# A change to a kernel

A Trainium2 kernel in raw Bass. Each change is traced through the code before it is run; then its result is given, and at the end why.

## The inputs

The reference program's inputs, by name, type and shape:

~~~text
x: float32 [8, 128, 128]
cond_1024: float32 [8, 128]
fside_Bx1x1024x16_0: float32 [8, 1, 128, 16]
L0_cond_router_W: float32 [256, 8]
L0_cond_router_bias: float32 [8]
L0_cond_w1: float32 [128, 256]
L0_cond_w3: float32 [128, 256]
L0_cond_w2: float32 [256, 128]
L0_cond_W1e: float32 [8, 128, 128]
L0_cond_W2e: float32 [8, 128, 128]
L0_ffn_router_w: float32 [8, 128]
L0_ffn_w1: float32 [128, 1536]
L0_ffn_w2: float32 [1536, 128]
L1_cond_W_z: float32 [128, 128]
L1_cond_U_z: float32 [128, 128]
L1_cond_C_z: float32 [128, 128]
L1_cond_b_z: float32 [128]
L1_cond_W_r: float32 [128, 128]
L1_cond_U_r: float32 [128, 128]
L1_cond_C_r: float32 [128, 128]
L1_cond_b_r: float32 [128]
L1_cond_W: float32 [128, 128]
L1_cond_U: float32 [128, 128]
L1_cond_C: float32 [128, 128]
L1_cond_b: float32 [128]
L1_ffn_W1: float32 [8, 128, 512]
L1_ffn_b1: float32 [8, 512]
L1_ffn_W2: float32 [8, 512, 128]
L1_ffn_b2: float32 [8, 128]
L1_ffn_gate_w: float32 [128, 8]
L1_ffn_gate_b: float32 [8]
L1_ffn_temperature: float32 []
L2_cond_W: float32 [128, 128]
L2_cond_fc_bias: float32 [128]
L2_ffn_gate_w: float32 [128, 8]
L2_ffn_gate_b: float32 [8]
L2_ffn_w1: float32 [8, 128, 512]
L2_ffn_b1: float32 [8, 512]
L2_ffn_w2: float32 [8, 512, 128]
L2_ffn_b2: float32 [8, 128]
L3_cond_Wx: float32 [128, 128]
L3_cond_Wh: float32 [128, 128]
L3_cond_b: float32 [128]
L3_ffn_P_w: float32 [64, 128]
L3_ffn_U1: float32 [12, 64]
L3_ffn_U2: float32 [12, 64]
L3_ffn_U3: float32 [12, 64]
L3_ffn_W1: float32 [12, 512, 128]
L3_ffn_W2: float32 [12, 128, 512]
L3_ffn_b2: float32 [12, 128]
~~~

## The kernel

This version passes the check below. Parts that the changes do not touch are left out, as marked.

~~~python
from contextlib import ExitStack
import concourse.bass as bass
from concourse import mybir
F32 = mybir.dt.float32
F32R = mybir.dt.float32r
ALU = mybir.AluOpType
ACT = mybir.ActivationFunctionType
AX = mybir.AxisListType
P = 128
B, T, D = 8, 128, 128
CT = 32
CHUNKS = T // CT
N = CT * B
TILES = N // P
E = 8
E3 = 12
NR3 = 3
F = 512
Q = F // P
# ... lines 20 to 36 left out
def layer_units(stream, k, first=0, last=LU):
# ... lines 38 to 47 left out
SIG_SLOT = [AT["C", 5, k] + 5 for k in range(CHUNKS)]
SIG_SLOT[2] = AT["C", 5, CHUNKS - 1] + 1
SIG_LATE = SIG_SLOT[1]
GELU_AGAIN = AT["F", 5, 1]
W1_SLOTS = [AT[stream, i, k] for k in (1, 2) for stream, i in zip("AAABBB", (7, 10, 13, 6, 7, 10))]
# ... lines 53 to 59 stand in the diff
    return u[0] in "CF" and u[:2] != ("C", 0) or u[0] in "AB" and u[1] in SET_ENDS
DOWNS = [n for n, u in enumerate(UNITS) if fills_y(u)]
# ... lines 62 to 73 left out
    return [2 * (n - C3), 2 * (n - C3) + 1] if C3 <= n < C3 + CT else []
L3_SCORE, L3_DW = [C3 + CT // 2 + i for i in (0, 8)]
W2_SLOTS = [C3 + CT // 2 + i for i in (-4, -3, -2, -1, 6, 7, 8, 9, 10, 11, 12, 13)]
POOL_FIRST = [0, 1, 2, 4]
W2_LATE = 6
B2_STEP = 12
L3_WIDE = 8
AHEAD = [C3 + CT - 3 + j for j in range(E3 // 2)]
def x_early(n):
    stream, i, k = unit(n)
# ... lines 84 to 91 stand in the diff
    names += [("zp", unit(n - 3)[2])] if unit(n - 3)[:2] == ("A", LU - 1) else []
    names += [("mid", 3)] if n == MID_SLOT + 4 else []
# ... lines 94 to 106 left out
def m_of(*name):
    return M_PRO + X.index(name)
# ... lines 109 to 111 left out
def routed(l, k):
    return 2 * k + l + 1 + ((l, k) == (1, CHUNKS - 1))
def at(start, n):
    return slice(start, start + n)
def made_by_act(n):
    return sum(stream in "FAB" or stream == "C" and i > 1 for stream, i, c in UNITS[:n + 1])
class OwnOrder:
    def __init__(self, engine, sem):
        self.engine, self.sem, self.n = engine, sem, 0
# ... lines 121 to 124 left out
def adaln_ffn_program(nc, a, out):
    with ExitStack() as ctx:
        def sb(name, shape, dtype=F32, scope=ctx):
            return scope.enter_context(nc.sbuf_tensor(name, shape, dtype))
        def parts(name, shape):
            return sb(name + "_hi", shape, F32R), sb(name + "_lo", shape, F32R)
        def psum(name):
            return ctx.enter_context(nc.psum_tensor(name, [P, 512], F32))
        def sem(name):
            return ctx.enter_context(nc.semaphore(name))
        ident = sb("ident", [P, P])
        sel_pair = sb("sel_pair", [P, N], F32R)
        rank_mask = sb("rank_mask", [P, B])
        earlier = sb("earlier", [P, E3, E3])
# ... lines 139 to 145 stand in the diff
        l3_b2 = sb("l3_b2", [P, D])
        condT = sb("condT", [D, B])
        bc = sb("bc", [P, 3 * E + 1])
        inv_temp = sb("inv_temp", [P, 1])
        b1T = sb("b1T", [P, 2 * E * Q])
# ... lines 151 to 161 left out
        product = sb("product", [P, 2 * N])
# ... lines 163 to 166 left out
        x1 = sb("x1", [P, T * B])
# ... lines 168 to 186 left out
        with ExitStack() as raw:
            stage = sb("stage", [P, E3 * F], scope=raw)
            l3_up_turned = sb("l3_up_turned", [P, E3, F], scope=raw)
# ... lines 190 to 208 left out
        with ExitStack() as early:
            l0_up = sb("l0_up", [P, E, P], scope=early)
            l0_dn = sb("l0_dn", [P, E, D], scope=early)
            l0_w13 = sb("l0_w13", [P, 2, 2 * P], scope=early)
            l0_w2 = sb("l0_w2", [P, 2, D], scope=early)
# ... lines 214 to 220 stand in the diff
            gru_w = sb("gru_w", [P, 3, D], scope=early)
            gru_u = sb("gru_u", [P, 3, D], scope=early)
            pair_bias = sb("pair_bias", [40, 4 * D], scope=early)
            gru_c = sb("gru_c", [P, 3 * D], scope=early)
            l0f_rw_in = sb("l0f_rw_in", [E, D], scope=early)
# ... lines 226 to 246 left out
        gap = sb("gap", [P, NG])
        table = sb("table", [P, 1])
# ... lines 249 to 255 stand in the diff
        mix2 = sb("mix2", [P, TILES, E3])
        top = sb("top", [P, E])
# ... lines 258 to 266 stand in the diff
            return t[:, :, :].rearrange("p e n -> p (e n)")
        def mix_places(l, c):
# ... lines 269 to 277 left out
        def mix_of(l, c, e, experts):
            for place, n in mix_places(l, c):
                if e < n:
                    return place.rearrange("p (i e t) -> p e i t", i=TILES, e=n)[:, at(e, experts), :, :]
                e -= n
# ... lines 283 to 288 left out
        Y = [psum("Y0"), psum("Y1")]
# ... lines 290 to 297 left out
        ld_bias, third_ready = sem("ld_bias"), sem("third_ready")
# ... lines 299 to 302 left out
        y_full, y_free = sem("y_full"), sem("y_free")
        m_full, m_free = sem("m_full"), sem("m_free")
        e_full, ga_full, gd_full = sem("e_full"), sem("ga_full"), sem("gd_full")
        l3_hid = sem("l3_hid")
        set_up = sem("set_up")
        l0_sig, silu_done = sem("l0_sig"), sem("silu_done")
# ... lines 309 to 315 stand in the diff
        mix_loaded = [sem(f"mix_loaded_{group}") for group in range(3)]
        summed = (sem("l1_summed"), sem("l2_summed"))
# ... lines 318 to 324 stand in the diff
        relu_done = sem("relu_done")
        rnn_pre, rnn_h = sem("rnn_pre"), sem("rnn_h")
# ... lines 327 to 339 left out
        small_loads = [
# ... lines 341 to 344 left out
            (cond_pair[32:40, :], a["cond_1024"]),
            (pair_bias[:, 0:D], a["L1_cond_b_z"].unsqueeze(0).to_broadcast([40, D])),
            (pair_bias[:, D:2 * D], a["L1_cond_b_r"].unsqueeze(0).to_broadcast([40, D])),
            (pair_bias[:, 2 * D:3 * D], a["L1_cond_b"].unsqueeze(0).to_broadcast([40, D])),
            (pair_bias[:, 3 * D:], a["L2_cond_fc_bias"].unsqueeze(0).to_broadcast([40, D])),
# ... lines 350 to 356 stand in the diff
            (l3_u_in[0:E3, :], a["L3_ffn_U1"]),
            (l3_u_in[E3:2 * E3, :], a["L3_ffn_U2"]),
            (l3_u_in[2 * E3:, :], a["L3_ffn_U3"]),
        ]
        late_loads = [(gru_w[:, g, :], a["L1_cond_W" + suffix]) for g, suffix in enumerate(("_z", "_r", ""))]
        late_loads += [(gru_u[:, g, :], a["L1_cond_U" + suffix]) for g, suffix in enumerate(("_z", "_r", ""))]
        late_loads += [
            (gate_w[:, 0, :], a["L1_ffn_gate_w"]),
            (gate_w[:, 1, :], a["L2_ffn_gate_w"]),
            (rnn_b[:, :], a["L3_cond_b"].unsqueeze(1)),
# ... lines 367 to 377 stand in the diff
        def bank_of(*name):
            return M[m_of(*name) % 2]
        block = ctx.enter_context(nc.Block())
        @block.sync
        def _(sp):
            x_by_step = a["x"].rearrange("b t d -> t b d")
            sp.dma_start(x_in[0:CT, :, :], x_by_step[0:CT, :, :]).then_inc(ld_x[0], 16)
            sp.dma_start(x_in[CT:T, :, :], x_by_step[CT:T, :, :]).then_inc(ld_x[1], 16)
            for dst, src in first_loads:
                sp.dma_start(dst, src).then_inc(ld_first, 16)
            sp.dma_start(l0_up[:, :, :], a["L0_cond_W1e"].rearrange("e c h -> c e h")).then_inc(ld_l0, 16)
            sp.dma_start(l0_w2[:, :, :], a["L0_cond_w2"].rearrange("(q p) d -> p q d", p=P)).then_inc(ld_l0, 16)
            sp.dma_start(l0_dn[:, :, :], a["L0_cond_W2e"].rearrange("e h c -> h e c")).then_inc(ld_l0, 16)
            sp.dma_start(l0f_up[:, :], a["L0_ffn_w1"]).then_inc(ld_l0f, 16)
# ... lines 392 to 398 stand in the diff
                sp.dma_start(dst, src).then_inc(ld_bias, 16)
            def load_pair(slot, to, source, pair, signal):
                sp.wait_ge(u_full, slot)
                sp.dma_start(to, source[:, at(2 * pair, 2)]).then_inc(signal, 16)
# ... lines 403 to 413 left out
            for b in range(W1_LOADS):
                sp.wait_ge(u_full, PACE[4] + 3 * b)
                sp.dma_start(stage[at(b * 32, 32), :].rearrange("p (j d) -> p j d", d=32),
                             a["L3_ffn_W1"].rearrange("e (j p) d -> p (e j) d", p=32)[:, :, at(b * 32, 32)]).then_inc(ld_w1, 16)
            def store_mix(l, c):
                done = MIXES.index((l, c)) + 1
                sp.wait_ge(mix_ready, done)
# ... lines 421 to 423 left out
            def load_mix(l, c, pieces=range(E)):
                done = MIXES.index((l, c)) + 1
                sp.wait_ge(mix_stored, 16 * (P // 32) * done)
                e = 0
                for piece, (place, experts) in enumerate(mix_places(l, c)):
                    if piece in pieces:
                        sp.dma_start(place.rearrange("p (i n) -> p i n", i=TILES),
                                     dmix[done - 1, :, at(e, experts), :].rearrange("i e n -> i (e n)").unsqueeze(0)
                                     .to_broadcast([P, TILES, experts * P])).then_inc(mix_loaded[min(piece, 2)], 16)
                    e += experts
            def load_w2(third, first):
                for b in range(W2_LOADS):
                    sp.wait_ge(u_full, first + b)
# ... lines 437 to 445 left out
            def store_spread(c):
                sp.wait_ge(comb_ready, 2 * CHUNKS + c + (c > 0))
# ... lines 448 to 450 left out
            def load_spread(c):
                sp.wait_ge(dw_stored, 16 * (P // 32) * (c + 1))
                if c:
                    sp.wait_ge(weighted_full, c * (E3 // 2))
                else:
                    sp.wait_ge(summed[0], CHUNKS)
                    sp.wait_ge(summed[1], CHUNKS - 1)
                sp.dma_start(l3_bc[:, :, :].rearrange("p e n -> p (e n)"),
                             dw1[c, :, :, :].rearrange("i e n -> (i e n)").unsqueeze(0).to_broadcast([P, N * E3])).then_inc(dw_loaded, 16)
# ... lines 460 to 464 left out
            for c in range(CHUNKS):
# ... lines 466 to 468 left out
                for i in range(TILES):
                    last = (c, i) == (CHUNKS - 1, TILES - 1)
                    sp.wait_ge(y_free, Y0_L3 + c * Y_L3 + (i + 1) * E3 // 4 + last)
# ... lines 472 to 474 left out
            sp.wait_ge(out_done, (CHUNKS * B - P // CT // 2) * 16)
            sp.wait_ge(out_last, P // CT // 2 * 16)
        @block.gpsimd
        def _(pool):
            own = OwnOrder(pool, pool_own)
# ... lines 480 to 488 stand in the diff
            own(pool.memset(earlier[:, :, :], 1.0))
            pool.memset(ones_row[:, :], 1.0).then_inc(consts, 1)
            own(pool.memset(sel_pair[:, :].bitcast(F32), 0.0))
            pool.memset(pair_w[:, :].bitcast(F32), 0.0).then_inc(zeros, 1)
# ... lines 493 to 510 left out
            def add(out, in0, in1):
# ... lines 512 to 516 left out
            own(nc.gpsimd.tensor_tensor(out=least, in0=least, in1=earlier[:, 0:E, 0:E].unsqueeze(1).to_broadcast([P, g, E, E]),
                                        op=ALU.mult))
            own(nc.gpsimd.tensor_tensor(out=both, in0=least, in1=least.rearrange("p g a b -> p g b a"), op=ALU.subtract))
            own(add(least[:, :, :, 0:4], both[:, :, :, 0:4], both[:, :, :, 4:8]))
# ... lines 521 to 527 stand in the diff
                                    op=ALU.subtract).then_inc(pair_ready, 1)
            pool.wait_ge(pair_ready, 1)
            pool.wait_ge(ld_late, 16 * LATE)
            nc.gpsimd.tensor_scalar(gru_u[:, 2, :], gru_u[:, 2, :], 0.5, None, ALU.mult).then_inc(gru_scaled, 1)
            pool.wait_ge(gru_scaled, 1)
            def gru_keep_of(step):
                h = h_states[:, at((step - 1) % CT * B, B)]
                if step:
                    pool.wait_ge(gru_h, step)
                pool.wait_ge(gru_gates, 2 * step + 2)
# ... lines 538 to 557 stand in the diff
            def scaled_low(c, j):
                pool.wait_ge(scaled_hi, c * (E3 // 2) + j + 1)
# ... lines 560 to 562 left out
                nc.gpsimd.tensor_tensor(out=scaled[1][:, 2 * j:2 * j + 2, :].rearrange("p e n -> p (e n)"),
                                        in0=source[:, j % 2, :],
                                        in1=scaled[0][:, 2 * j:2 * j + 2, :].rearrange("p e n -> p (e n)"),
                                        op=ALU.subtract).then_inc(scaled_all, 1)
            def hidden_low(c, half):
                pool.wait_ge(l3_hid_hi, 2 * c + half + 1)
                nc.gpsimd.tensor_tensor(out=hid3[1][:, half, :], in0=gated[:, half, :], in1=hid3[0][:, half, :],
                                        op=ALU.subtract).then_inc(l3_hid_all, 1)
# ... lines 571 to 580 left out
        def _(sc):
# ... lines 582 to 588 left out
            sc.wait_ge(zeros, 1)
            load_small(small_loads[:9])
            def sigmoid_c():
                sc.wait_ge(m_free, M_PRO)
                nc.scalar.activation(sig_a[:, 0:T * B // P * E], score[:, 0:T * B // P * E], ACT.Sigmoid).then_inc(l0_sig, 1)
            def mid_copies(n):
                if n == MID_SLOT + 1:
                    m = bank_of("mid", 0)
                    sc.wait_ge(m_full, m_of("mid", 0) + 1)
                    nc.scalar.activation(l2_uT[:, :], m[:, 0:P], ACT.Copy)
                    nc.scalar.activation(l2_wT[:, :], m[:, P:2 * P], ACT.Copy).then_inc(m_free, 1)
                if n == MID_SLOT + 2:
                    m = bank_of("mid", 2)
# ... lines 602 to 607 stand in the diff
                    sc.wait_ge(m_free, m_of("mid", 3))
                    nc.scalar.activation(l3_sT[:, :], bank_of("mid", 3)[:, 0:NR3 * E3], ACT.Copy).then_inc(m_free, 1)
# ... lines 610 to 643 left out
            def sigmoid_l0(n):
                if n in SIG_SLOT:
                    sc.wait_ge(m_free, m_of("logits", SIG_SLOT.index(n)) + 1)
# ... lines 647 to 663 left out
            def scaled_first_high(j):
                sc.wait_ge(weighted_full, j + 1)
                sc.wait_ge(u_full, AT["B", 2 * j + 1, CHUNKS - 1] + 1)
                nc.scalar.activation(scaled[0][:, 2 * j:2 * j + 2, :].rearrange("p e n -> p (e n)"), l3_weighted[:, j % 2, :],
                                     ACT.Copy).then_inc(scaled_hi, 1)
# ... lines 669 to 763 left out
        def _(dve):
            own = OwnOrder(dve, dve_own)
            v = nc.vector
            def tt(out, in0, in1, op):
                return v.tensor_tensor(out=out, in0=in0, in1=in1, op=op)
# ... lines 769 to 772 left out
            def stt(out, in0, scalar, in1, op0, op1):
                return v.scalar_tensor_tensor(out=out, in0=in0, scalar=scalar, in1=in1, op0=op0, op1=op1)
            def grp(t, g, n):
                return t[:, 0:g * n].rearrange("p (g n) -> p g n", g=g)
            def over(t, g, n):
                return t[:, 0:g].unsqueeze(2).to_broadcast([P, g, n])
            def by_tile(bank):
# ... lines 780 to 838 left out
            def split_l1(step):
# ... lines 840 to 845 left out
                cols = at(half * (N // 2), N // 2)
# ... lines 847 to 875 left out
            def route_c(tiles, parts):
                g = len(tiles)
                cols, den_c, okay_c = at(tiles[0] * E, g * E), den[:, at(tiles[0], g)], okay[:, at(tiles[0], g)]
# ... lines 879 to 934 left out
            def finish(n):
                stream, i, k = unit(n)
                if (stream, i) == ("C", 0):
                    dve.wait_ge(e_full, k + 1)
                    stt(silu[:, :], act[:, :], 1.0, U[n % 2][:, :], ALU.add, ALU.mult).then_inc(silu_done, 1)
                if (stream, i) == ("C", 1):
                    dve.wait_ge(u_full, n + 1)
                    dve.wait_ge(silu_done, k + 1)
                    stt(gated[:, n % 4, :], silu[:, :], 0.5, U[n % 2][:, :], ALU.mult, ALU.mult).then_inc(gd_full, 1)
            def add_l0(n, part):
# ... lines 945 to 948 left out
                if (stream, i) == ("C", 1):
                    if part == 0:
                        dve.wait_ge(y_full, j + 1)
                        v.tensor_copy(acc_a[:, :, :], by_tile(Y[j % 2])).then_inc(y_free, 1)
                        dve.wait_ge(y_free, j + 1)
# ... lines 954 to 960 left out
            def taken(*name):
                dve.wait_ge(m_full, m_of(*name) + 1)
                return bank_of(*name)
            def later_set_up():
                m = taken("mid", 1)
                dve.wait_ge(m_free, m_of("mid", 0) + 1)
                tt(pair_bias[:, 0:3 * D], pair_bias[:, 0:3 * D], m[0:40, 0:3 * D], ALU.add).then_inc(m_free, 1)
            def take_sums(n):
# ... lines 969 to 971 left out
                if (stream, i, k) == ("C", 5, 0):
                    dve.wait_ge(m_free, m_of("mid", 2) + 1)
                if (stream, i, k) == ("C", 5, 1):
                    dve.wait_ge(m_free, m_of("mid", 3) + 1)
                if (stream, i) == ("C", 5):
                    ts(c0[k % 2][:, :], taken("c", k)[:, 0:N], 1.0 / 3.0, ALU.mult).then_inc(m_free, 1)
                if (stream, i) == ("F", 5):
                    tt(x1[:, at(k * N, N)], xT[:, at(k * N, N)], taken("f", k)[:, 0:N], ALU.add).then_inc(m_free, 1)
                stream, i, k = unit(n - 5)
                if (stream, i) == ("C", 5):
                    v.tensor_copy(score[:, 0:S], taken("logits", k)[:, 0:S]).then_inc(m_free, 1)
            def turn_w1(n):
                if n in W1_SLOTS:
# ... lines 985 to 991 stand in the diff
                    e = W1_SLOTS.index(n - 2)
                    dve.wait_ge(w1_hi, e + 1)
                    tt(l3_up[1][:, e, :], l3_up_turned[:, e, :], l3_up[0][:, e, :], ALU.subtract).then_inc(w1_split, 1)
            def w2_low(e):
                dve.wait_ge(w2_hi, e + 1)
                tt(l3_dn[1][:, e, :, :], l3_dn_turned[:, e, :, :], l3_dn[0][:, e, :, :], ALU.subtract).then_inc(w2_split, 1)
# ... lines 998 to 1006 left out
            def route_f_quarter(n, quarter):
                for k, slot in enumerate(SIG_SLOT):
                    place = 4 * (n - slot - 1) + quarter - 1
# ... lines 1010 to 1013 left out
                    if place in (3, 4):
                        rank_mask_top(TILES, E, (cmp_a, cmp_b), parts=(place - 3,))
                    if place in (5, 6, 7):
                        f_router_weights(k, (place - 5,))
            def chunk_of(t, k):
                return t[:, at(k * N, N)]
# ... lines 1020 to 1031 stand in the diff
                l, x = int(stream == "B"), chunk_of(x1, k)
                ends = i == LU - 1
                ins = tt(chunk_of(x3, k) if ends and l else x, x, product[:, at(part * N, N)], ALU.add)
# ... lines 1035 to 1042 left out
                add_weighed(n, 1)
            def add_layer(n, lags):
# ... lines 1045 to 1057 stand in the diff
            def routing_scores(l, k):
                bank = taken(f"logits{l}", k)
                tt(grp(score, TILES, E), grp(bank, TILES, E),
                   bc[:, (1 + l) * E:(2 + l) * E].unsqueeze(1).to_broadcast([P, TILES, E]), ALU.add).then_inc(m_free, 1)
                dve.wait_ge(m_free, m_of(f"logits{l}", k) + 1)
# ... lines 1063 to 1065 left out
            def layer_sums(n):
                stream, i, k = unit(n - 3)
                if (stream, i) == ("A", LU - 1):
                    tt(z1m[:, :].rearrange("p (t b) -> p t b", b=B), taken("zp", k)[:, N:].rearrange("p (t b) -> p t b", b=B),
                       rank_mask[:, 0:B].unsqueeze(1).to_broadcast([P, CT, B]), ALU.mult).then_inc(z_scaled, 1)
                stream, i, k = unit(n - 4)
# ... lines 1072 to 1085 stand in the diff
                          turned[:, :, :].unsqueeze(2).to_broadcast([P, TILES, P // 32, 32]),
                          group_mask[:, :].unsqueeze(1).unsqueeze(3).to_broadcast([P, TILES, P // 32, 32]), ALU.mult)
            def turn_mix(l, k):
                done = MIXES.index((l, k))
                dve.wait_ge(comb_ready, routed(l, k))
                if done:
                    dve.wait_ge(mix_stored, 16 * (P // 32) * done)
# ... lines 1093 to 1099 stand in the diff
                        if back == 0:
                            routing_scores(l, k)
                        slow = (l, k) == (0, 0)
                        if back == 1:
# ... lines 1104 to 1106 left out
                        if back == 2 + slow:
                            rank_mask_top(TILES, E, (cmp_a, cmp_b))
                        if back == 3:
                            softmax_terms(routed(l, k), TILES, E)
# ... lines 1111 to 1119 stand in the diff
                              h3[:, at(c * N + B, N)].rearrange("p (t b) -> p b t", b=B)).then_inc(l3_ready, 1)
            def l3_residual(c):
# ... lines 1122 to 1125 left out
            def l3_scores(idx, bank):
                dve.wait_ge(m_full, idx + 1)
                v.tensor_copy(R3[0][:, :], bank[:, 0:GR * E3]).then_inc(m_free, 1)
                dve.wait_ge(m_free, idx + 1)
# ... lines 1130 to 1134 left out
            def l3_weights(c):
                dve.wait_ge(comb_ready, 2 * CHUNKS + c + (c > 0))
                turn_weights(third[:, :, :], third_turned, dwT_third).then_inc(third_ready, 1)
# ... lines 1138 to 1146 left out
            def l3_scale_first(j):
# ... lines 1148 to 1151 left out
                tt(l3_weighted[:, j % 2, :].rearrange("p (e i t) -> p e i t", e=2, i=TILES), bc_of(j), twice(l3_in), ALU.mult).then_inc(weighted_full, 1)
            def l3_low_first(j):
                dve.wait_ge(scaled_hi, j + 1)
                dve.wait_ge(y_full, filled_by("B", 2 * j + 1, CHUNKS - 1) + 1)
                tt(scaled[1][:, 2 * j:2 * j + 2, :].rearrange("p e n -> p (e n)"), l3_weighted[:, j % 2, :],
                   scaled[0][:, 2 * j:2 * j + 2, :].rearrange("p e n -> p (e n)"), ALU.subtract).then_inc(scaled_odd, 1)
# ... lines 1158 to 1200 left out
            for n in range(A_START, SLOTS):
# ... lines 1202 to 1215 left out
                for part in range(0 if later else 2, 4):
                    add_l0(n - 3, part)
                layer_sums(n)
# ... lines 1219 to 1225 stand in the diff
            def l3_scale(c, j):
                done = c * (E3 // 2) + j
# ... lines 1228 to 1230 left out
                tt(weighted[:, j % 2, :].rearrange("p (e i t) -> p e i t", e=2, i=TILES), bc_of(j), twice(l3_in), ALU.mult).then_inc(weighted_full, 1)
# ... lines 1232 to 1234 left out
            def l3(c, route_next):
# ... lines 1236 to 1248 left out
                dve.wait_ge(m_full, sums + 1)
                if c:
                    dve.wait_ge(out_done, c * (B * 16))
                v.tensor_copy(acc_a[:, :, :], by_tile(M[0])).then_inc(m_free, 1)
                dve.wait_ge(m_free, sums + 1)
# ... lines 1254 to 1256 left out
                for j, (i, e0, count) in enumerate(down_groups(c)):
                    dve.wait_ge(y_full, y0 + j + 1)
                    for e4 in range(count):
# ... lines 1260 to 1264 left out
                        else:
                            ins.then_inc(y_free, 1)
                            dve.wait_ge(y_free, y0 + j + 1)
# ... lines 1268 to 1275 left out
        def _(pe):
# ... lines 1277 to 1284 left out
            def tmm(out, lhsT, rhs, start=True, stop=True, shared=False):
                cols = lhsT.shape[-1]
                if width == whole:
                    return mm(out, lhsT, rhs, start, stop, shared)
                for col in range(0, cols, width):
                    part = at(col, min(width, cols - col))
                    last = mm(out[part, :], lhsT[:, part], rhs, start, stop, shared)
                return last
# ... lines 1293 to 1302 left out
            def wait_m(idx):
                pe.wait_ge(m_free, idx - 1)
            def transpose_tiles(bank, acc):
                for i in range(TILES):
                    last = turn(bank[:, i * P:(i + 1) * P], acc[:, i, :])
                last.then_inc(m_full, 1)
# ... lines 1309 to 1324 left out
            def router_c():
# ... lines 1326 to 1329 left out
                tmm(M[0][:, 64:64 + E], l0f_rw_in[:, :], ident[0:E, 0:E]).then_inc(m_full, 1)
# ... lines 1331 to 1336 left out
                last.then_inc(m_full, 1)
            def bank(*name):
                wait_m(m_of(*name))
                return bank_of(*name)
            def later_set_up():
# ... lines 1342 to 1344 left out
                turn(m[:, P:2 * P], l2_w_in[:, :]).then_inc(m_full, 1)
                m = bank("mid", 1)
                pe.wait_ge(set_up, 2)
# ... lines 1348 to 1354 stand in the diff
                m = bank("mid", 3)
                tmm(m[:, 0:NR3 * E3], l3_p_in[:, :], l3_uT[:, :]).then_inc(m_full, 1)
            def gru_inputs(chunk):
                for g, bank in ((0, ZR[:, 0:N]), (1, HH[:, 0:N]), (2, HH[:, N:2 * N])):
                    tmm(bank, pair_w[:, g * D:(g + 1) * D].bitcast(F32), sel_pair[:, :].bitcast(F32), g != 2, False, True)
                    tmm(bank, gru_w[:, g, :], x1[:, at(chunk * N, N)], False, False, True)
            def gru_gates_of(step):
                if step == 0:
                    pe.wait_ge(gru_scaled, 1)
                else:
                    pe.wait_ge(gru_h, step)
                if step == 0:
                    pe.wait_ge(pair_ready, 1)
                if step % CT == 0:
                    pe.wait_ge(m_free, m_of("f", step // CT) + 1)
                    gru_inputs(step // CT)
                h = h_states[:, at((step - 1) % CT * B, B)]
                for g in (1, 0):
                    tmm((ZR, HH)[g][:, at(step % CT * B, B)], gru_u[:, g, :], h, False, False, True).then_inc(gru_zr, 1)
            def gru_cand_of(step):
                pe.wait_ge(gru_rh, step + 1)
                tmm(HH[:, at(N + step % CT * B, B)], gru_u[:, 2, :], rh[:, :], False, False, True).then_inc(gru_hh, 1)
# ... lines 1377 to 1381 left out
            def rnn_step(step, product):
                if step:
                    pe.wait_ge(rnn_h, step)
                product(ZR[:, at(step % CT * B, B)], rnn_w[:, 1, :], h3[:, at(step * B, B)], False, False, True).then_inc(rnn_pre, 1)
# ... lines 1386 to 1393 left out
            def project(n, halves=(0, 1)):
# ... lines 1395 to 1399 left out
                for h in halves:
                    u = U[n % 2][:, h * N:(h + 1) * N]
                    if stream in "AB":
                        cols = at((2 * i + h) % Q * P, P)
# ... lines 1404 to 1431 left out
            def down_layer(n):
                stream, i, k = unit(n)
                j = filled_by(stream, i, k)
                cols = at(i // 2 % 2 * N if i < 12 else 0, N)
# ... lines 1436 to 1447 left out
            def fill_y(n):
                j = DOWNS.index(n + 1)
                pe.wait_ge(y_free, j - 1)
                tmm(Y[j % 2][:, 0:P], ident[:, :], ident[:, :])
            def down(n, halves=(0, 1)):
# ... lines 1453 to 1463 left out
                if 0 in halves:
                    wait_hidden(n)
                    if j >= 2:
                        pe.wait_ge(y_free, j - 1)
# ... lines 1468 to 1481 left out
            def logits(n):
# ... lines 1483 to 1488 left out
                else:
                    pe.wait_ge(m_free, m_of("zp", k) + 1)
# ... lines 1491 to 1493 left out
                last.then_inc(m_full, 1)
            def sums_l0(n):
                stream, i, k = unit(n - 4)
                if (stream, i) == ("C", 5):
                    pe.wait_ge(y_free, DOWNS.index(n - 4) + 1)
                    transpose_tiles(bank("c", k), acc_a)
                if (stream, i) == ("F", 5):
                    pe.wait_ge(y_free, DOWNS.index(n - 4) + 1)
                    transpose_tiles(bank("f", k), acc_b)
                stream, i, k = unit(n - 5)
                if (stream, i) == ("C", 5):
                    pe.wait_ge(m_free, m_of("c", k) + 1)
                    m = bank("logits", k)
# ... lines 1507 to 1523 stand in the diff
                    pe.wait_ge(z_scaled, k + 1)
                    tmm(bank_of("zp", k)[:, 0:N], l2_uT[:, :], z1m[:, :], False, True, True).then_inc(pre_full, 1)
            def l2_inner(n):
                if unit(n - 3)[:2] == ("A", LU - 1):
# ... lines 1528 to 1532 left out
                    tmm(m[:, N:], l2_v[:, :], x, False, True, True).then_inc(m_full, 1)
            def idle(*_):
                pass
            def l3_scores(c, idx, bank, product):
# ... lines 1537 to 1540 left out
                last.then_inc(m_full, 1)
# ... lines 1542 to 1569 left out
            for n in range(A_START, SLOTS):
# ... lines 1571 to 1577 left out
                for step in rnn[:1]:
                    if step % CT == 0:
# ... lines 1580 to 1586 stand in the diff
                    rnn_step(step, tmm)
                l2_inner(n)
                l3_first(n)
            def l3(c, step, route_next):
# ... lines 1591 to 1603 left out
                    if n == 8 and route_next:
                        l3_scores(c + 1, m0, M[1], mm)
                pe.wait_ge(l3_ready, 2 * c + 2)
                wait_m(m0 + 1 if route_next else m0)
                pe.wait_ge(third_ready, c + 1)
                for i in range(TILES):
                    mm(M[0][:, i * D:(i + 1) * D], dwT_third[:, i * P:(i + 1) * P], l3_b2[:, :], True, False)
                    last = mm(M[0][:, i * D:(i + 1) * D], x3_c[:, i * P:(i + 1) * P], ident[:, :], False, True)
                last.then_inc(m_full, 1)
                n = 0
                for j, (i, e0, count) in enumerate(down_groups(c)):
                    pe.wait_ge(y_free, y0 + j - 1)
                    if c == i == 0:
                        pe.wait_ge(w2_split, e0 + count)
                    for q in range(2 * Q):
                        hid, w = (hid3[0], (0, 1)) if q < Q else (hid3[1], (0,))
                        if j == 0 and q % 2 == 0:
                            pe.wait_ge(l3_hid_hi if q < Q else l3_hid_all, 2 * c + q % Q // 2 + 1)
# ... lines 1622 to 1659 left out
~~~

## The check

Each version is built for the chip and then run in the instruction-level simulator with its race detector on. The run must end, and the outputs must be finite and agree with the reference within bounds. A version can fail by a data race, a semaphore race, a deadlock, NaN or inf, wrong values, a read of memory that it has not written, or a refusal by the build. The simulator fills memory that was never written with NaN and refuses most reads of bytes that still belong to an earlier tile.

## Change 1, to the kernel above

~~~diff
--- before.py
+++ after.py
@@ -53,7 +53,6 @@
 SETS = {0: 2, 4: 2, 8: 2, 12: 1, 14: 1}
 SET_ENDS = [i + 2 * experts - 1 for i, experts in SETS.items()]
 SET_EXPERTS = {i + 2 * experts - 1: experts for i, experts in SETS.items()}
-BIAS_LAG = 7
 def unit(n):
     return UNITS[n] if 0 <= n < len(UNITS) else ("", 0, 0)
 def fills_y(u):
@@ -84,8 +83,7 @@
     return [("logits0", k)] if (stream, i) == ("A", 0) else [("logits1", k)] if (stream, i) == ("B", 0) else []
 def x_mid(n):
     names = [(name, unit(n - lag)[2]) for name, lag, place in (
-        ("c", 4, ("C", 5)), ("f", 4, ("F", 5)), ("logits", 5, ("C", 5)), ("sum0", BIAS_LAG, ("A", 0)),
-        ("sum1", BIAS_LAG, ("B", 0))) if unit(n - lag)[:2] == place]
+        ("c", 4, ("C", 5)), ("f", 4, ("F", 5)), ("logits", 5, ("C", 5))) if unit(n - lag)[:2] == place]
     return names
 def x_late(n):
     names = [("mid", m) for m in range(3) if n == MID_SLOT + m // 2]
@@ -139,7 +137,7 @@
         limits = sb("limits", [P, E + E3])
         rows = sb("rows", [1, 3 * E + 1])
         rnn_b = sb("rnn_b", [D, 1])
-        b2 = [sb(f"l{l}_b2", [P, D], F32R) for l in (1, 2)]
+        b2T = sb("b2T", [P, 2 * E])
         gate_w = sb("gate_w", [P, 2, E])
         l2_v = sb("l2_v", [P, B * R])
         rnn_w = sb("rnn_w", [P, 2, D])
@@ -214,7 +212,7 @@
             silu = sb("silu", [P, 512], scope=early)
             act = sb("act", [P, 512], scope=early)
             cond_pair = sb("cond_pair", [40, D], scope=early)
-            b1_in = sb("b1_in", [2 * E * Q, P], scope=early)
+            b1_in = sb("b1_in", [2 * E * Q + 2 * E, P], scope=early)
             relu = sb("relu", [P, 2, 512], scope=early)
             l0f_up = sb("l0f_up", [P, 12 * P], scope=early)
             l0f_dn = sb("l0f_dn", [P, 12, D], scope=early)
@@ -249,7 +247,6 @@
         comb = sb("comb", [P, NG])
         comb_x = sb("comb_x", [P, T * B // P * E])
         mix, mix_turned = sb("mix", [P, 32]), sb("mix_turned", [P, 32])
-        comb_turned = sb("comb_turned", [P, TILES, 32])
         group_mask = sb("group_mask", [P, P // 32])
         comb_b = sb("comb_b", [P, TILES * E])
         comb_f = [comb_b, sb("comb_odd", [P, TILES * E])]
@@ -258,9 +255,6 @@
         den = sb("den", [P, E])
         okay = sb("okay", [P, E])
         R12 = [score, sig_a, sig_b, rank, mask, gap, top, den]
-        combT_a = sb("combT_a", [P, N], F32R)
-        combT_b = sb("combT_b", [P, N], F32R)
-        mix_parts = sb("mix_parts", [P, TILES, 32], F32R)
         pair_w = sb("pair_w", [P, 4 * D], F32R)
         dmix = nc.dram_tensor("dmix", (2 * CHUNKS, TILES, E, P), F32, kind="Internal").ap()
         def flat(t):
@@ -309,7 +303,7 @@
         gru_zr, gru_gates, gru_rh = sem("gru_zr"), sem("gru_gates"), sem("gru_rh")
         gru_hh, gru_cand, gru_h, gru_keep = sem("gru_hh"), sem("gru_cand"), sem("gru_h"), sem("gru_keep")
         l1_split, z_scaled, pre_full, l2_gelu = sem("l1_split"), sem("z_scaled"), sem("pre_full"), sem("l2_gelu")
-        pair_ready, gru_scaled, b2_ready = sem("pair_ready"), sem("gru_scaled"), sem("b2_ready")
+        pair_ready, gru_scaled = sem("pair_ready"), sem("gru_scaled")
         w1_turned, w1_hi, w1_split, w2_hi = sem("w1_turned"), sem("w1_hi"), sem("w1_split"), sem("w2_hi")
         w2_turned, w2_split = sem("w2_turned"), sem("w2_split")
         mix_ready, mix_stored = sem("mix_ready"), sem("mix_stored")
@@ -318,7 +312,6 @@
         zeros, scaled_odd = sem("zeros"), sem("scaled_odd")
         ge_made, ranked_c = sem("ge_made"), sem("ranked_c")
         soft_gap, soft_tanh, comb_ready = sem("soft_gap"), sem("soft_tanh"), sem("comb_ready")
-        combT_ready = sem("combT_ready")
         dw_stored, dw_loaded, weighted_full = sem("dw_stored"), sem("dw_loaded"), sem("weighted_full")
         scaled_hi, scaled_all = sem("scaled_hi"), sem("scaled_all")
         l3_hid_hi, l3_hid_all = sem("l3_hid_hi"), sem("l3_hid_all")
@@ -350,7 +343,9 @@
             (l2_v[:, :].rearrange("i (b r) -> i b r", b=B), a["fside_Bx1x1024x16_0"].rearrange("b o i r -> (o i) b r")),
             (l2_w_in[:, :], a["L2_cond_W"]),
             (b1_in[0:E * Q, :], a["L1_ffn_b1"].rearrange("e (q p) -> (e q) p", p=P)),
-            (b1_in[E * Q:, :], a["L2_ffn_b1"].rearrange("e (q p) -> (e q) p", p=P)),
+            (b1_in[at(E * Q, E * Q), :], a["L2_ffn_b1"].rearrange("e (q p) -> (e q) p", p=P)),
+            (b1_in[at(2 * E * Q, E), :], a["L1_ffn_b2"]),
+            (b1_in[at(2 * E * Q + E, E), :], a["L2_ffn_b2"]),
             (l3_p_in[:, :], a["L3_ffn_P_w"]),
         ]
         address_loads = [
@@ -367,11 +362,7 @@
             (rnn_w[:, 0, :], a["L3_cond_Wx"]),
             (rnn_w[:, 1, :], a["L3_cond_Wh"]),
         ]
-        def b2_raw(l, part, parts=1):
-            return l3_up_turned[:, l, part * D:(part + parts) * D]
-        bias_loads = [(b2_raw(l, part // 2)[at(32 * b + part * E, E), :], a[f"L{l + 1}_ffn_b2"])
-                      for l in range(2) for b in range(P // 32) for part in range(3)]
-        bias_loads += [(l3_b2[at(32 * b, E3), :], a["L3_ffn_b2"]) for b in range(P // 32)]
+        bias_loads = [(l3_b2[at(32 * b, E3), :], a["L3_ffn_b2"]) for b in range(P // 32)]
         FIRST, SMALL, LATE = len(first_loads), len(small_loads) + len(address_loads), len(late_loads)
         def low_of(j):
             return (scaled_all, POOL_FIRST.index(j) + 1) if j in POOL_FIRST else (scaled_odd, (j - 1) // 2)
@@ -392,7 +383,7 @@
             sp.dma_start(l0f_dn[:, :, :], a["L0_ffn_w2"].rearrange("(q p) d -> p q d", p=P)).then_inc(ld_l0f, 16)
             for dst, src in address_loads:
                 sp.dma_start(dst, src).then_inc(ld_small, 16)
-            sp.wait_ge(zeros, 5)
+            sp.wait_ge(zeros, 2)
             for dst, src in late_loads:
                 sp.dma_start(dst, src).then_inc(ld_late, 16)
             for dst, src in bias_loads:
@@ -480,9 +471,8 @@
             own(pool.memset(ident[:, :], 0.0))
             pool.affine_select(out=ident[:, :], in_=ident[:, :], compare_op=ALU.not_equal, fill=1.0,
                                base=0, pattern=[[-1, P]], channel_multiplier=1).then_inc(ident_made, 1)
-            for t in (cond_pair[:, :], b2_raw(0, 0, 2), b2_raw(1, 0, 2), l3_b2[:, :]):
+            for t in (cond_pair[:, :], l3_b2[:, :]):
                 pool.memset(t, 0.0).then_inc(zeros, 1)
-            pool.memset(mix_parts[:, :, :].bitcast(F32), 0.0).then_inc(zeros, 1)
             own(pool.memset(rank_mask[:, :], 1.0 / (D * R)))
             own(pool.memset(group_mask[:, :], 1.0))
             own(pool.memset(mix[:, :], 0.0))
@@ -521,7 +511,7 @@
             own(add(both[:, :, :, 0:2], least[:, :, :, 0:2], least[:, :, :, 2:4]))
             add(rank[:, at(TILES * E, g * E)].rearrange("p (g a) -> p g a", g=g), both[:, :, :, 0], both[:, :, :, 1]).then_inc(ranked_c, 1)
             pool.wait_ge(m_free, m_of("mid", 1) + 1)
-            pool.wait_ge(zeros, 6)
+            pool.wait_ge(zeros, 3)
             own(nc.gpsimd.tensor_tensor(out=pair_bias[:, 3 * D:], in0=pair_bias[:, 3 * D:], in1=cond_pair[:, :], op=ALU.add))
             own(nc.gpsimd.tensor_copy(pair_w[0:40, :], pair_bias[:, :]))
             nc.gpsimd.tensor_tensor(out=pair_w[32:40, :], in0=pair_bias[32:40, :], in1=pair_w[32:40, :],
@@ -538,20 +528,8 @@
                 nc.gpsimd.tensor_scalar(z_part, zr_s[:, 0, :], 0.5, 0.5, ALU.mult, ALU.add)
                 own(nc.gpsimd.tensor_scalar(zh[:, :], zr_s[:, 0, :], -0.5, 0.5, ALU.mult, ALU.add))
                 nc.gpsimd.tensor_tensor(out=keep, in0=zh[:, :], in1=h, op=ALU.mult).then_inc(gru_keep, 1)
-            def b2_part(l, part):
-                if (l, part) == (0, 0):
-                    pool.wait_ge(ld_bias, 16 * len(bias_loads))
-                rounded = [b2_raw(l, 2 + side).bitcast(F32R) for side in range(2)]
-                if part < 2:
-                    own(nc.gpsimd.tensor_copy(rounded[part], b2_raw(l, part)))
-                if part == 2:
-                    own(nc.gpsimd.tensor_tensor(out=b2_raw(l, 1), in0=b2_raw(l, 1), in1=rounded[1].bitcast(F32), op=ALU.subtract))
-                if part == 3:
-                    nc.gpsimd.tensor_tensor(out=b2[l][:, :], in0=rounded[0].bitcast(F32), in1=b2_raw(l, 1), op=ALU.add).then_inc(b2_ready, 1)
             for step in range(T):
                 gru_keep_of(step)
-                if B2_STEP <= step < B2_STEP + 8:
-                    b2_part((step - B2_STEP) // 4, (step - B2_STEP) % 4)
             pool.wait_ge(y_full, DOWNS.index(AT["F", 5, CHUNKS - 1]) + 1)
             for t in (spread[:, :], third[:, :, :]):
                 pool.memset(t, 0.0).then_inc(l3_consts, 1)
@@ -602,6 +580,7 @@
                     sc.wait_ge(m_full, m_of("mid", 2) + 1)
                     sc.wait_ge(m_free, m_of("mid", 1) + 1)
                     nc.scalar.activation(b1T[:, :], m[:, 0:2 * E * Q], ACT.Copy)
+                    nc.scalar.activation(b2T[:, :], m[:, at(2 * E * Q, 2 * E)], ACT.Copy)
                     nc.scalar.activation(l3_uT[:, :], m[0:DA, 256:256 + NR3 * E3], ACT.Copy).then_inc(m_free, 1)
                 if n == MID_SLOT + 5:
                     sc.wait_ge(m_full, m_of("mid", 3) + 1)
@@ -985,7 +964,6 @@
                     e = W1_SLOTS.index(n)
                     if e == 0:
                         dve.wait_ge(ld_w1, 16 * W1_LOADS)
-                        dve.wait_ge(b2_ready, 2)
                     v.transpose(l3_up_turned[:, e, :].rearrange("p (q b f) -> p b q f", q=Q, f=32),
                                 stage[:, at(e * F, F)].rearrange("p (b q f) -> p b q f", q=Q, f=32)).then_inc(w1_turned, 1)
                 if n - 2 in W1_SLOTS:
@@ -1020,12 +998,14 @@
             def weigh(n):
                 stream, i, k = unit(n)
                 l, j, first = int(stream == "B"), DOWNS.index(n), i // 2 + 1 - SET_EXPERTS[i]
-                cols = slice(0, SET_EXPERTS[i] * N)
                 if first <= 4:
                     dve.wait_ge(mix_loaded[first // 2], 16 * mix_loads(l, k, first // 2))
                 dve.wait_ge(y_full, j + 1)
-                by_expert = [t[:, cols].rearrange("p (e i t) -> p e i t", i=TILES, t=P) for t in (product, Y[j % 2])]
-                tt(by_expert[0], by_expert[1], mix_of(l, k, first, SET_EXPERTS[i]), ALU.mult).then_inc(y_free, 1)
+                for e in range(SET_EXPERTS[i]):
+                    by_tile = [t[:, at(e * N, N)].rearrange("p (i t) -> p i t", i=TILES) for t in (product, Y[j % 2])]
+                    last = stt(by_tile[0], by_tile[1], b2T[:, at(l * E + first + e, 1)],
+                               mix_of(l, k, first + e, 1)[:, 0, :, :], ALU.add, ALU.mult)
+                last.then_inc(y_free, 1)
                 dve.wait_ge(y_free, j + 1)
             def add_weighed(n, part):
                 stream, i, k = unit(n)
@@ -1045,13 +1025,6 @@
                 for i, lag, step in lags:
                     if unit(n - lag)[0] in ("A", "B") and unit(n - lag)[1] == i:
                         step(n - lag)
-            def add_bias(n):
-                for l, stream in enumerate("AB"):
-                    if unit(n - BIAS_LAG)[:2] == (stream, 0):
-                        k = unit(n - BIAS_LAG)[2]
-                        x = chunk_of(x1, k)
-                        tt(x, x, taken(f"sum{l}", k)[:, 0:N], ALU.add).then_inc(m_free, 1)
-                        dve.wait_ge(m_free, m_of(f"sum{l}", k) + 1)
             ADDS = [(3, 5, weigh), (3, 6, add_first), (3, 7, add_second), (7, 4, weigh), (7, 5, add_first), (7, 6, add_second),
                     (11, 3, weigh), (11, 4, add_first), (11, 5, add_second), (13, 3, weigh), (13, 4, add_first)]
             LAST_ADDS = [(LU - 1, 3, weigh), (LU - 1, 3, add_first)]
@@ -1072,14 +1045,6 @@
                 if (stream, i) == ("A", LU - 1):
                     dve.wait_ge(l2_gelu, k + 1)
                     v.tensor_copy(l2_x[:, :], l2_in[:, :]).then_inc(m_free, 1)
-            def split_weights(l, k):
-                dve.wait_ge(comb_ready, routed(l, k))
-                exact = grp(mix, TILES, E)
-                parts = mix_parts[:, :, :].rearrange("p i (s e) -> p i s e", e=E)
-                if (l, k) == (0, 0):
-                    dve.wait_ge(zeros, 5)
-                own(v.tensor_copy(parts[:, :, 0:3:2, :], exact.unsqueeze(2).to_broadcast([P, TILES, 2, E])))
-                own(tt(parts[:, :, 1, :], exact, parts[:, :, 0, :], ALU.subtract))
             def turn_weights(weights, turned, on_groups):
                 own(v.transpose(turned[:, :, :].rearrange("p i t -> p (i t)"), weights.rearrange("p i t -> p (i t)")))
                 return tt(on_groups[:, :].rearrange("p (i b t) -> p i b t", i=TILES, t=32),
@@ -1093,7 +1058,7 @@
                 v.transpose(mix_turned[:, :], mix[:, :]).then_inc(mix_ready, 1)
             def routing(n):
                 for l, stream in enumerate("AB"):
-                    for back in (0, 1, 2, 3, 4, 5):
+                    for back in (0, 1, 2, 3, 4):
                         if unit(n - back)[:2] != (stream, 0):
                             continue
                         k = unit(n - back)[2]
@@ -1111,9 +1076,6 @@
                         if back == 4:
                             softmax_combine(TILES, E, mix)
                             turn_mix(l, k)
-                        if back == 5:
-                            split_weights(l, k)
-                            turn_weights(mix_parts[:, :, :].bitcast(F32), comb_turned, (combT_a, combT_b)[l]).then_inc(combT_ready, 1)
             def l3_gather(c):
                 dve.wait_ge(rnn_h, (c + 1) * CT)
                 v.tensor_copy(l3_in.rearrange("p (b t) -> p b t", b=B),
@@ -1219,7 +1181,6 @@
                 routing(n)
                 l3_first(n)
                 add_layer(n, ADDS)
-                add_bias(n)
                 turn_w1(n)
                 turn_w2(n)
                 l3_ahead(n)
@@ -1348,7 +1309,7 @@
                 tmm(m[0:40, 0:3 * D], cond_tok[:, 0:40], gru_c[:, :]).then_inc(m_full, 1)
             def address_set_up():
                 m = bank("mid", 2)
-                tmm(m[:, 0:2 * E * Q], b1_in[:, :], ident[0:2 * E * Q, 0:2 * E * Q])
+                tmm(m[:, 0:2 * E * Q + 2 * E], b1_in[:, :], ident[0:2 * E * Q + 2 * E, 0:2 * E * Q + 2 * E])
                 tmm(m[0:DA, 256:256 + NR3 * E3], l3_u_in[:, :], ident[0:NR3 * E3, 0:NR3 * E3]).then_inc(m_full, 1)
             def score_set_up():
                 pe.wait_ge(m_free, m_of("mid", 2) + 1)
@@ -1507,17 +1468,6 @@
                     for t, x in enumerate(tiles(c0[k % 2])):
                         last = tmm(m[:, t * E:(t + 1) * E], x, l0f_rw[:, :])
                     last.then_inc(m_full, 1)
-            def layer_bias(n):
-                for l, stream in enumerate("AB"):
-                    if unit(n - BIAS_LAG)[:2] == (stream, 0):
-                        k = unit(n - BIAS_LAG)[2]
-                        m = bank(f"sum{l}", k)
-                        pe.wait_ge(combT_ready, 2 * k + l + 1)
-                        if k == 0:
-                            pe.wait_ge(b2_ready, l + 1)
-                        if (l, k) == (0, 0):
-                            pe.wait_ge(ld_bias, 16 * len(bias_loads))
-                        tmm(m[:, 0:N], b2[l][:, :].bitcast(F32), (combT_a, combT_b)[l][:, :].bitcast(F32)).then_inc(m_full, 1)
             def l2_pre(n):
                 if unit(n - 4)[:2] == ("A", LU - 1):
                     k = unit(n - 4)[2]
@@ -1580,7 +1530,6 @@
                         rnn_inputs(step // CT, tmm)
                     rnn_step(step, tmm)
                 sums_l0(n)
-                layer_bias(n)
                 l2_pre(n)
                 down(n - 2)
                 for step in rnn[1:]:
~~~

### Trace

1. Diff in order.
- `BIAS_LAG` and the X names `sum0`/`sum1` go, so every later `m_of` shifts.
- `b2` (two [P, D]) becomes `b2T` [P, 16]; `b1_in` grows to 80 rows; `comb_turned`, `combT_a/b`, `mix_parts` go.
- Semaphores `b2_ready` and `combT_ready` go.
- `small_loads` gains two b2 loads; `bias_loads` keeps only the four `l3_b2` blocks.
- `zeros` thresholds go 5→2 and 6→3; two memset groups go.
- Pool `b2_part` goes; ACT gains a copy to `b2T`; DVE loses a `b2_ready` wait in `turn_w1`.
- `weigh` becomes one `stt` per expert; `add_bias`, `split_weights` and routing `back == 5` go.
- PE `address_set_up` widens to 80 columns; `layer_bias` goes with its waits on `combT_ready`, `b2_ready` and `ld_bias`.

2. Mathematics. The old form added sum_e mix_e*b2_e through a matmul and sum_e mix_e*Y_e through `weigh`. The new one computes (Y_e + b2_e)*mix_e per expert. Y has d on partitions and tokens free, so a [P, 1] scalar per d is the right shape. The two forms are equal up to rounding.

3. Indices. With `SETS`, i=3 gives first = 3//2+1-2 = 0; i=7 gives 2; i=11 gives 4; i=13 gives 7-1 = 6; i=15 gives 7. Experts 0..7 are each hit once. The `b2T` column is l*8+first+e, 0..15. `b1_in` rows: 0..31 and 32..63 are b1, 64..71 L1 b2, 72..79 L2 b2. The transpose puts them in m columns 0..79, and ACT copies `at(64, 16)`. The orders match. The `l3_u` result starts at column 256, with no overlap.

4. Is the `stt` legal? in0 is `Y[j % 2]` in PSUM, in1 is the mix in SBUF, the scalar is SBUF fp32, and the output is SBUF. That is one PSUM tensor input, which the Trainium skill's PSUM page permits. All operands start at partition 0, so no quadrant mismatch arises. `mix_of(...,1)[:, 0, :, :]` has shape p, 2, 128, matching `by_tile` [P, 2, 128]. Expert first+1 was inside the same place before, since the old slice `at(e, 2)` took both from it.

5. Does `last.then_inc(y_free, 1)` cover the first `stt`? VectorE's queue is strict FIFO and both reads lie before the increment; `dve.wait_ge(y_free, j + 1)` then precedes the add that reads `product`. The count stays one per set. This closes.

6. Who orders `b2T`? ACT writes it before the `l3_uT` copy that increments `m_free` for mid 2. DVE has `dve.wait_ge(m_free, m_of("mid", 2) + 1)` at C,5,0, long before the first `weigh` of A,3,0. The wait closes this one.

7. M banks. Eight names go (4 chunks × 2), so the total keeps its parity, and the hard-coded `M[0]` and `M[1]` in `l3` still fit. Inside the loop the banks follow `bank_of`. PE waits `m_free >= idx-1`. With names removed, an item following zp now needs fewer frees than before, and DVE frees in the printed order: zp from the previous slot in `layer_sums`, then logits in `routing`. No cycle appears. The lines that build X are left out, but they use these same functions.

8. `zeros`. Pool increments for `cond_pair` (1), `l3_b2` (2), `pair_w` (3). SP waits 2 before the late and bias loads, so the memset of `l3_b2` precedes its DMAs. Pool waits 3 before using `pair_w` and `cond_pair`. ACT waits 1 for `cond_pair`. The counts agree.

9. x1 hazards. The first DVE rewrite of an x1 chunk used to be `add_bias`; now it is `add_first` after A,3. `weigh` waits `y_full` for A,3, which PE posts after the GRU inputs and logits of that chunk. So no reader loses protection.

10. Removed waits. `turn_w1`'s `b2_ready` wait guarded `b2_raw`, which aliased `l3_up_turned`; that alias is gone, so nothing is left to guard. `combT_ready` guarded only removed buffers. The `mix` rewrite is still ordered on DVE behind `turn_mix`.

11. `ld_bias`. Its increments remain: `sp.dma_start(dst, src).then_inc(ld_bias, 16)` for four loads into `l3_b2`. Which waits remain? Before, Pool had `pool.wait_ge(ld_bias, 16 * len(bias_loads))` in `b2_part(0, 0)`, and PE had `pe.wait_ge(ld_bias, 16 * len(bias_loads))` in `layer_bias` at (0, 0). Both are deleted. The PE wait stood beside `b2_ready`, which already depended on Pool's `ld_bias` wait, so for b2 alone it was superfluous. `ld_bias` also covered the other destination of `bias_loads`, `l3_b2`.

12. The reader of `l3_b2` is in PE `l3`: `mm(M[0][...], dwT_third[...], l3_b2[:, :], True, False)`. Its printed waits are `l3_ready >= 2c+2`, `wait_m(...)` and `third_ready >= c+1`. For c=0, `third_ready` comes from DVE's `turn_weights(third, third_turned, dwT_third)`, behind `comb_ready`; `l3_ready` comes from DVE copies; `m_free` comes from evacuations. None waits on `ld_bias`.

13. Could another DMA wait on SP stand in? SP issues the bias loads and goes on to `load_pair` and the stage loads with waits on `u_full`, which orders only issue. The Trainium skill's DMA page says only the full completion count says a DMA's data landed, tells authors to wait on that DMA's completion semaphore, and says DMAs through one queue are not ordered in completion. `ld_w1`, `mix_loaded` and the rest are not that semaphore. A wait on `ld_bias` in PE lines 1542-1569 or 1591-1603 would cover it, but those are left out and no printed line shows one.

14. Effect: by time the load finishes far ahead of `l3`, so values would be right, but with no wait on `ld_bias` the DMA write of `l3_b2` rows and the PE read likely have no happens-before edge. The race detector reports such a pair.

15. SBUF shrinks, so no space fault arises. `b1_in` as lhsT has K=80 and M=128 with ident 80×80, which is legal. `load_small(small_loads[:9])` takes the first nine; the b2 loads are appended near the end, and `SMALL` is a `len`. The waits on `ld_small` are left out.

16. Weighing: the arithmetic, indices, banks and `zeros` counts all hold. The one fault found is the orphaned `ld_bias`: likely writes of `l3_b2` by four DMAs against PE's matmul read in `l3`, met on every schedule unless an unprinted line waits. The forecast is a data race.

Verdict before the run: it fails with a data race (chance of passing: 22 in 100).

### Result

The version failed with a semaphore race.

~~~text
SemaphoreRace: The program ends on core 0 but no engine of the core is ordered after these semaphore increments. Wait for each on core 0 before the program ends (a plain Pool drain also waits for Pool's own DMAs):
  semaphore $111 ld_bias: SP (I-81) (incremented it to 16), SP (I-82) (incremented it to 32), SP (I-83) (incremented it to 48), SP (I-84) (incremented it to 64)
~~~

## Trying a fix

Steps 11 and 12 found it: with both `ld_bias` waits deleted, nothing is ordered after the increments to 16, 32, 48 and 64, which are SP's I-81 to I-84, the four `l3_b2` loads. PE must wait for all 64 before `l3` reads `l3_b2`.

~~~diff
--- before.py
+++ after.py
@@ -1556,4 +1556,6 @@
                 wait_m(m0 + 1 if route_next else m0)
                 pe.wait_ge(third_ready, c + 1)
+                if c == 0:
+                    pe.wait_ge(ld_bias, 16 * len(bias_loads))
                 for i in range(TILES):
                     mm(M[0][:, i * D:(i + 1) * D], dwT_third[:, i * P:(i + 1) * P], l3_b2[:, :], True, False)
~~~

PE now waits for `16 * len(bias_loads)` = 64, the full count of four DMAs, just before its first `l3_b2` matmul. That orders the increments before the end and the loads before the read; later chunks follow in PE's order. The loads wait only for `zeros` at 2, which Pool reaches early, so no deadlock cycle appears. The remaining risk is a second fault that the message hid, likely in left-out lines around the new `b2T` path. Chance of passing: 85 in 100.

The patched version passed the check.

The run confirms that the wait removes the race without exposing a second fault in the simulator; the patched version was not run on a chip. It cures the fault and gives up no part of the change. "PE must wait" is too strong: a wait on DVE before it posts `third_ready` would order PE too. The left-out lines named in the forecast were a guess. `B2_STEP = 12` stays, with no printed use.

## Why change 1 failed

The deciding rule is the message's own: each DMA's semaphore increment must be ordered before some engine by the program's end. Before the change, the Pool wait in `b2_part` and the PE wait in `layer_bias` gave that order. The PE wait, coming earlier in PE's program than `l3`, also protected the read of `l3_b2`, a pair that the message does not name.

Whether a chip would be harmed is unclear and was not run. The loads are issued early and `l3` comes very late, so stale rows are unlikely, but in the failed version no wait on `ld_bias` excludes them.

The trace in hindsight. Steps 11 and 12 reached the right lines. The fault is in steps 14 and 16, which let the read of `l3_b2` decide the class: "The race detector reports such a pair." That took the pair as unordered, but the run reached the program's end without reporting a data race. No step asked what becomes of four increments that nothing observes. Step 11 had already listed them beside the two deleted waits, and the check lists a semaphore race apart from a data race, though it defines neither. The rule itself is printed only in the message, but the question could have been asked from the printed lines, without any knowledge of a later reader.

Step 9 rests on PE posting `y_full` "after the GRU inputs and logits of that chunk" and quotes no line for it. Step 7's "No cycle appears" was likewise asserted without going through the counts. The patched version keeps both arrangements and passes, which supports them only for the simulator.

To carry over. When a change removes consumers that shared a DMA semaphore with a surviving load, list every remaining wait on it and the count that each reaches. If no engine is ordered after a DMA's increment by the program's end, expect this checker to report it. The rule concerns the increment and does not depend on who reads the buffer.
